# A change to a kernel

A Trainium2 kernel in Tile for eight cores. Each change is traced through the code before it is run; then its result is given, and at the end why.

## The inputs

From the reference program:

~~~python
kernel_name = 'mk_xattn_ffn_d1_seqx_r8_928edb'
~~~

The reference program's inputs, by name, type and shape, before any split over the cores:

~~~text
x: bfloat16 [4, 256, 512]
ctx_4096: bfloat16 [4, 1601, 512]
L0_xattn_Wq: bfloat16 [512, 512]
L0_xattn_Wk: bfloat16 [512, 128]
L0_xattn_Wv: bfloat16 [512, 128]
L0_xattn_Wo: bfloat16 [512, 512]
L0_ffn_gate_w: bfloat16 [16, 512]
L0_ffn_u: bfloat16 [896, 512]
L0_ffn_g: bfloat16 [896, 512]
L0_ffn_d: bfloat16 [512, 896]
~~~

## The kernel

This version passes the check below.

~~~python
import numpy as np
import ml_dtypes
from contextlib import ExitStack
from concourse import mybir
BF = mybir.dt.bfloat16
F32 = mybir.dt.float32
I32 = mybir.dt.int32
ACT = mybir.ActivationFunctionType
ALU = mybir.AluOpType
AX = mybir.AxisListType
NK = 1601
NT = 13
NQ = 64
NCH = 2
def input_shard_spec():
    return {
        "x": (("core_a", "core_b"), "hbm", None),
        "ctx_4096": (("core_a", "core_b"), None, None),
    }
def kernel(tc, ins, outs):
    nc = tc.nc
    x = ins["x"][0]
    ctx = ins["ctx_4096"][0]
    Wq, Wk, Wv, Wo = (ins["L0_xattn_" + n] for n in ("Wq", "Wk", "Wv", "Wo"))
    gw, uw, gg, dw = (ins["L0_ffn_" + n] for n in ("gate_w", "u", "g", "d"))
    out = outs[0]
    mask_np = np.zeros((128, 8), np.float32)
    for g in range(8):
        mask_np[g * 16:(g + 1) * 16, g] = 0.25
    sel_np = np.zeros((16, 896), np.float32)
    for e in range(16):
        sel_np[e, e * 56:(e + 1) * 56] = 0.5
    mask_d = nc.inline_tensor(mask_np, name="c_mask")
    ident_d = nc.inline_tensor(np.eye(128, dtype=np.float32).astype(ml_dtypes.bfloat16), name="c_ident")
    identf_d = nc.inline_tensor(np.eye(64, dtype=np.float32), name="c_identf")
    sel_d = nc.inline_tensor(sel_np.astype(ml_dtypes.bfloat16), name="c_sel")
    with ExitStack() as es:
        cp = es.enter_context(tc.sbuf_pool(name="const", bufs=1))
        wp = es.enter_context(tc.sbuf_pool(name="work", bufs=2))
        ep = es.enter_context(tc.sbuf_pool(name="expp", bufs=3))
        ps = es.enter_context(tc.psum_pool(name="psc", bufs=2))
        pv = es.enter_context(tc.psum_pool(name="ppv", bufs=1))
        pm = es.enter_context(tc.psum_pool(name="pmi", bufs=1))
        x_s = cp.tile([128, 512], BF, name="x_s")
        x_r = cp.tile([64, NCH, 512], BF, name="x_r")
        ctxT = cp.tile([128, 4, 1664], BF, name="ctxT")
        wq_s = cp.tile([128, 4, 512], BF, name="wq_s")
        wqp = cp.tile([128, 4, 4, 8, 16], BF, name="wqp")
        wk_s = cp.tile([128, 4, 128], BF, name="wk_s")
        wv_s = cp.tile([128, 4, 128], BF, name="wv_s")
        wo_s = cp.tile([128, 4, 512], BF, name="wo_s")
        gT = cp.tile([128, 4, 896], BF, name="gT")
        uT = cp.tile([128, 4, 896], BF, name="uT")
        dT = cp.tile([128, 7, 512], BF, name="dT")
        gwT = cp.tile([128, 4, 16], BF, name="gwT")
        mask = cp.tile([128, 8], F32, name="mask")
        ident = cp.tile([128, 128], BF, name="ident")
        identf = cp.tile([64, 64], F32, name="identf")
        sel = cp.tile([16, 896], BF, name="sel")
        kT = cp.tile([128, NT * 128], BF, name="kT")
        vx = cp.tile([128, NT, 8, 17], BF, name="vx")
        qz = cp.tile([128, NCH, 8, 4, NQ], BF, name="qz")
        xn = cp.tile([128, 512], BF, name="xn")
        xnT = cp.tile([128, 4, 128], BF, name="xnT")
        CUT = ((0, 384), (384, 768), (768, 1152), (1152, 1600))
        nc.sync.dma_start(out=x_s[:], in_=x)
        nc.scalar.dma_start(out=wk_s[:], in_=Wk.rearrange("(c p) n -> p c n", p=128))
        nc.scalar.dma_start(out=wq_s[:], in_=Wq.rearrange("(c p) n -> p c n", p=128))
        nc.scalar.dma_start(out=wv_s[:], in_=Wv.rearrange("(c p) n -> p c n", p=128))
        nc.scalar.preload_act_table(ACT.Exp)
        nc.gpsimd.dma_start(out=ident[:], in_=ident_d[:, :])
        nc.gpsimd.dma_start(out=mask[:], in_=mask_d[:, :])
        for a, b in CUT:
            nc.sync.dma_start_transpose(out=ctxT[:, :, a:b], in_=ctx[a:b, :])
        with nc.allow_non_contiguous_dma(reason="one key"):
            nc.gpsimd.dma_start(out=ctxT[:, :, 1600:1601], in_=ctx[1600:1601, :].rearrange("o (c p) -> p c o", p=128))
        nc.gpsimd.dma_start(out=x_r[:], in_=x.rearrange("(c q) n -> q c n", q=NQ))
        nc.gpsimd.dma_start(out=sel[:], in_=sel_d[:, :])
        nc.gpsimd.dma_start(out=identf[:], in_=identf_d[:, :])
        for t in range(2):
            for r2 in range(2):
                nc.gpsimd.dma_start(
                    out=wo_s[:, t * 2 + r2, :],
                    in_=Wo[t * 256:(t + 1) * 256, :].rearrange("(a r d) n -> r a d n", r=2, d=16)[r2],
                )
        nc.sync.dma_start_transpose(out=gwT[:], in_=gw[:, :])
        nc.sync.dma_start_transpose(out=gT[:], in_=gg[:, :])
        nc.sync.dma_start_transpose(out=uT[:], in_=uw[:, :])
        nc.sync.dma_start_transpose(out=dT[:], in_=dw[:, :])
        nc.gpsimd.memset(vx[:], 1.0)
        nc.gpsimd.memset(vx[:, NT - 1], 0.0)
        nc.gpsimd.memset(vx[0:NK - (NT - 1) * 128, NT - 1, :, 16:17], 1.0)
        nc.gpsimd.memset(kT[:, NK:], 0.0)
        es.enter_context(tc.manual_schedule(engines={mybir.EngineType.PE, mybir.EngineType.Activation, mybir.EngineType.DVE}))
        def layernorm(dst, src, p):
            st = wp.tile([p, 6], F32, name="ln_st")
            mv = wp.tile([p, 2], F32, name="ln_mv")
            y = wp.tile([p, 1], F32, name="ln_y")
            a = wp.tile([p, 1], F32, name="ln_a")
            v = wp.tile([p, 1], F32, name="ln_v")
            nc.vector.bn_stats(out=st[:], in_=src)
            nc.vector.bn_aggr(out=mv[:], in_=st[:])
            nc.vector.tensor_scalar(out=v[:], in0=mv[:, 1:2], scalar1=1e-5, scalar2=0.5, op0=ALU.add, op1=ALU.mult)
            nc.vector.tensor_scalar(out=y[:].bitcast(I32), in0=v[:].bitcast(I32), scalar1=-0.5,
                                    scalar2=float(0x5F3759DF - (1 << 22)), op0=ALU.mult, op1=ALU.add)
            for _ in range(2):
                nc.vector.scalar_tensor_tensor(out=a[:], in0=y[:], scalar=v[:], in1=y[:], op0=ALU.mult, op1=ALU.mult)
                nc.vector.scalar_tensor_tensor(out=y[:], in0=a[:], scalar=1.5, in1=y[:], op0=ALU.subtract, op1=ALU.mult)
            nc.vector.tensor_scalar(out=dst, in0=src, scalar1=mv[:, 0:1], scalar2=y[:], op0=ALU.subtract, op1=ALU.mult)
        def qproj(ch, q0):
            qp = pm.tile([128, 512], F32, name="misc")[:, 0:4 * NQ].rearrange("p (r q) -> p r q", r=4)
            for r in range(4):
                for c in range(4):
                    nc.tensor.matmul(qp[:, r, :], wqp[:, c, r].rearrange("p g d -> p (g d)"), xnT[:, c, q0:q0 + NQ],
                                     start=(r == 0 and c == 0), stop=(c == 3), skip_group_check=True)
            return qp
        def qmask(ch, qp, g, eng):
            if eng == "a":
                nc.scalar.mul(qz[:, ch, g], qp, mask[:, g:g + 1])
            else:
                nc.vector.tensor_scalar(out=qz[:, ch, g], in0=qp, scalar1=mask[:, g:g + 1], scalar2=None, op0=ALU.mult)
        def kproj(pool, name, a, b, eng):
            kp = pool.tile([128, 512], F32, name=name)
            for c in range(4):
                nc.tensor.matmul(kp[:, 0:b - a], wk_s[:, c, :], ctxT[:, c, a:b], start=(c == 0), stop=(c == 3))
            eng(kT[:, a:b], kp[:, 0:b - a])
        def vproj(pool, name, t0, t1):
            vp = pool.tile([128, 512], F32, name=name)
            n = min(128, NK - t0 * 128)
            for t in range(t0, t1):
                o = (t - t0) * 128
                for c in range(4):
                    nc.tensor.matmul(vp[0:n, o:o + 128], ctxT[:, c, t * 128:t * 128 + n], wv_s[:, c, :],
                                     start=(t == t0 and c == 0), stop=(c == 3), skip_group_check=True)
            nc.vector.tensor_copy(vx[0:n, t0:t1, :, 0:16],
                                  vp[0:n, 0:(t1 - t0) * 128].rearrange("p (t g d) -> p t g d", t=t1 - t0, g=8))
        layernorm(xn[:], x_s[:], 128)
        for c in range(4):
            src = wq_s[:, c, :].rearrange("p (g r d) -> p r g d", g=8, r=4)
            (nc.scalar.copy if c < 2 else nc.gpsimd.tensor_copy)(wqp[:, c], src)
        kproj(pv, "acc", 0, 384, nc.scalar.copy)
        tp = ps.tile([128, 1536], F32, name="sc")
        tpb = tp[:, 0:256].bitcast(BF)
        for c in range(4):
            nc.tensor.transpose(tpb[:, c * 128:(c + 1) * 128], xn[:, c * 128:(c + 1) * 128], ident[:])
        nc.vector.tensor_copy(xnT[:].rearrange("p c q -> p (c q)"), tpb)
        qp0 = qproj(0, 0)
        for g in range(8):
            qmask(0, qp0, g, "a" if g == 1 else "v")
        vproj(pv, "acc", 0, 3)
        def bg0():
            for i in range(1, 4):
                a, b = i * 384, (i + 1) * 384
                kproj(pm, "misc", a, b, nc.vector.tensor_copy)
                yield
                vproj(pm, "misc", i * 3, i * 3 + 3)
                yield
            kproj(pm, "misc", 1536, NK, nc.vector.tensor_copy)
            vproj(pm, "misc", 12, 13)
            yield
            qp = qproj(1, NQ)
            for g in range(8):
                qmask(1, qp, g, "v")
            yield
        def tail(ch, acc, final):
            nbank = [0]
            cur = [None]
            def bank():
                if not final:
                    return pm.tile([128, 512], F32, name="misc")
                if nbank[0] >= 6:
                    nbank[0] += 1
                    return (pv if nbank[0] == 7 else pm).tile([128, 512], F32, name="acc" if nbank[0] == 7 else "misc")
                if nbank[0] % 3 == 0:
                    cur[0] = ps.tile([128, 1536], F32, name="sc")
                b = cur[0][:, (nbank[0] % 3) * 512:(nbank[0] % 3 + 1) * 512]
                nbank[0] += 1
                return b
            copy2 = nc.scalar.copy if final else nc.vector.tensor_copy
            rd = wp.tile([128, 8, 2, 1], F32, name="rd")
            at = wp.tile([128, 8, 2, 16], BF, name="at")
            accv = acc[:, 0:272].rearrange("p (g r d) -> p g r d", g=8, r=2)
            nc.vector.reciprocal(rd[:], accv[:, :, :, 16:17])
            nc.vector.tensor_tensor(out=at[:], in0=accv[:, :, :, 0:16], in1=rd[:].to_broadcast([128, 8, 2, 16]),
                                    op=ALU.mult)
            if final:
                xp = bank()
                nc.tensor.matmul(xp[0:64, :], ident[0:64, 0:64], x_r[:, ch, :], start=True, stop=False,
                                 skip_group_check=True)
            yield
            yield
            aT = wp.tile([128, 2, 128], BF, name="aT")
            tp = bank()
            tpb = tp[:, 0:128].bitcast(BF)
            for t in range(2):
                nc.tensor.transpose(tpb[:, t * 128:(t + 1) * 128],
                                    at[:, t * 4:(t + 1) * 4].rearrange("p g r d -> p (g r d)"), ident[:])
                copy2(aT[:, t], tpb[:, t * 128:(t + 1) * 128])
            yield
            yield
            if not final:
                xp = bank()
            for k in range(4):
                t, r2 = k // 2, k % 2
                nc.tensor.matmul(xp[0:64, :], aT[:, t, r2 * 64:(r2 + 1) * 64], wo_s[:, k, :],
                                 start=(k == 0 and not final), stop=(k == 3), skip_group_check=True)
            if final:
                x1 = xp[0:64, :]
            else:
                x1t = wp.tile([64, 512], F32, name="x1")
                nc.vector.tensor_tensor(out=x1t[:], in0=xp[0:64, :], in1=x_r[:, ch, :], op=ALU.add)
                x1 = x1t[:]
            x2f = wp.tile([64, 512], F32, name="x2f")
            layernorm(x2f[:], x1, 64)
            if final:
                ob = bank()
                for h in range(2):
                    nc.tensor.matmul(ob[h * 64:h * 64 + 64, 0:256], ident[0:64, 0:64],
                                     x_r[:, ch, h * 256:(h + 1) * 256], start=True, stop=False, skip_group_check=True)
                for k in range(4):
                    t, r2 = k // 2, k % 2
                    for h in range(2):
                        nc.tensor.matmul(ob[h * 64:h * 64 + 64, 0:256], aT[:, t, r2 * 64:(r2 + 1) * 64],
                                         wo_s[:, k, h * 256:(h + 1) * 256], start=False, stop=False,
                                         skip_group_check=True)
            for _ in range(4):
                yield
            x2T = wp.tile([128, 4, 64], BF, name="x2T")
            x2lT = wp.tile([128, 4, 64], BF, name="x2lT")
            tp = bank()
            for c in range(4):
                nc.tensor.transpose(tp[:, c * 64:(c + 1) * 64], x2f[:, c * 128:(c + 1) * 128], identf[:])
            v2, v2l = (w[:].rearrange("p c q -> p (c q)") for w in (x2T, x2lT))
            copy2(v2, tp[:, 0:256])
            nc.vector.tensor_tensor(out=v2l, in0=tp[:, 0:256], in1=v2, op=ALU.subtract)
            yield
            yield
            lp = bank()
            for j, w in enumerate((x2T, x2lT)):
                for c in range(4):
                    nc.tensor.matmul(lp[0:64, 0:16], w[:, c, :], gwT[:, c, :], start=(j == 0 and c == 0),
                                     stop=(j == 1 and c == 3), skip_group_check=True)
            lg = lp[0:64, 0:16]
            m8 = wp.tile([64, 8], F32, name="m8")
            nm = wp.tile([64, 1], F32, name="nm")
            ee = wp.tile([64, 16], F32, name="ee")
            em = wp.tile([64, 16], F32, name="em")
            ws = wp.tile([64, 1], F32, name="ws")
            wb = wp.tile([64, 16], BF, name="wb")
            nc.vector.max(out=m8[:], in_=lg)
            nc.vector.tensor_scalar(out=nm[:], in0=m8[:, 0:1], scalar1=-1.0, scalar2=None, op0=ALU.mult)
            nc.scalar.activation(ee[:], lg, ACT.Exp, bias=nm[:])
            nc.vector.scalar_tensor_tensor(out=em[:], in0=lg, scalar=m8[:, 1:2], in1=ee[:], op0=ALU.is_ge,
                                           op1=ALU.mult, accum_out=ws[:])
            nc.vector.reciprocal(ws[:], ws[:])
            nc.vector.tensor_scalar(out=wb[:], in0=em[:], scalar1=ws[:], scalar2=None, op0=ALU.mult)
            yield
            yield
            def gu(b, o, wt, m0, m1, fst):
                for m in range(m0, m1):
                    for c in range(4):
                        nc.tensor.matmul(b[:, o + (m - m0) * 64:o + (m - m0 + 1) * 64], wt[:, c, m * 128:(m + 1) * 128],
                                         x2T[:, c, :], start=fst, stop=(c == 3), skip_group_check=True)
                        fst = False
            def gatew():
                wtp = bank() if not final else lp
                wtb = wtp[0:16, 64:96].bitcast(BF)
                nc.tensor.transpose(wtb, wb[:], ident[0:64, 0:64])
                wT = wp.tile([16, 64], BF, name="wT")
                copy2(wT[:], wtb)
                return wT
            def gateb(wT):
                wbp = bank()
                for m in range(7):
                    nc.tensor.matmul(wbp[:, m * 64:(m + 1) * 64], sel[:, m * 128:(m + 1) * 128], wT[:],
                                     start=(m == 0), stop=True, skip_group_check=True)
                wB = wp.tile([128, 448], BF, name="wB")
                copy2(wB[:], wbp[:, 0:448])
                return wB
            hT = wp.tile([128, 7, 64], BF, name="hT")
            if final:
                halves = ((0, 4), (4, 7))
                gb = []
                for m0, m1 in halves:
                    b = bank()
                    gu(b, 0, gT, m0, m1, True)
                    gu(b, 256, uT, m0, m1, False)
                    gb.append((b, b))
                    if m0 == 0:
                        wT = gatew()
                wB = gateb(wT)
            else:
                wT = gatew()
                yield
                wB = gateb(wT)
                yield
                halves = ((0, 2), (2, 4), (4, 6), (6, 7))
                gb = [None] * 4
            dp = None
            for i, (m0, m1) in enumerate(halves):
                n = (m1 - m0) * 64
                if final:
                    g_, u_ = gb[i][0][:, 0:n], gb[i][1][:, 256:256 + n]
                else:
                    b = bank()
                    gu(b, 0, gT, m0, m1, True)
                    yield
                    gu(b, 256, uT, m0, m1, False)
                    g_, u_ = b[:, 0:n], b[:, 256:256 + n]
                th = wp.tile([128, 256], F32, name="th")
                uw_ = wp.tile([128, 256], F32, name="uw")
                nc.scalar.activation(th[:, 0:n], g_, ACT.Tanh, scale=0.5)
                nc.vector.tensor_tensor(out=uw_[:, 0:n], in0=u_, in1=wB[:, m0 * 64:m1 * 64], op=ALU.mult)
                nc.vector.scalar_tensor_tensor(out=th[:, 0:n], in0=th[:, 0:n], scalar=1.0, in1=g_,
                                               op0=ALU.add, op1=ALU.mult)
                nc.vector.tensor_tensor(out=hT[:, m0:m1].rearrange("p m q -> p (m q)"), in0=th[:, 0:n],
                                        in1=uw_[:, 0:n], op=ALU.mult)
                if final:
                    for m in range(m0, m1):
                        for h in range(2):
                            nc.tensor.matmul(ob[h * 64:h * 64 + 64, 0:256], hT[:, m, :],
                                             dT[:, m, h * 256:(h + 1) * 256], start=False, stop=(m == 6),
                                             skip_group_check=True)
                else:
                    yield
                    yield
            if not final:
                dp = bank()
                for m in range(7):
                    nc.tensor.matmul(dp[0:64, :], hT[:, m, :], dT[:, m, :], start=(m == 0), stop=(m == 6))
                    if m % 2 == 1:
                        yield
                res = cp.tile([64, 512], BF, name="res0")
                nc.vector.tensor_tensor(out=res[:], in0=dp[0:64, :], in1=x1, op=ALU.add)
                yield
            else:
                res = cp.tile([128, 256], BF, name="res1")
                nc.vector.tensor_copy(res[:, 0:128], ob[:, 0:128])
                nc.scalar.copy(res[:, 128:256], ob[:, 128:256])
            P, F = (128, 256) if final else (64, 512)
            every = cp.tile([P, 8, F], BF, name=f"every{ch}")
            with tc.collective(replica_groups=[list(range(8))], shared_outs=[every[:]], sems=1) as cc:
                (recv,) = cc.sems
                inc = cc.remote_dma_broadcast_einops(every[:], res[:], remote_sem=recv, repeat="R p f -> S p R f")
                cc.wait_inc(recv, inc, acquire=[every[:]])
            ov = out.rearrange("b (h c q) n -> c q (b h) n", h=2, c=NCH)[ch]
            if final:
                nc.sync.dma_start(out=ov[:, :, 0:256], in_=every[0:64])
                nc.scalar.dma_start(out=ov[:, :, 256:512], in_=every[64:128])
            else:
                nc.sync.dma_start(out=ov, in_=every[:])
            yield
        banks = []
        for ch in range(NCH):
            for T in range(4):
                banks += [(ch, 3 * T + j, s) for s in range(4) for j in range(3)]
            banks += [(ch, 12, s) for s in range(4)]
        groups = [banks[i:i + 3] for i in range(0, len(banks), 3)]
        def scores(grp):
            sc = ps.tile([128, 1536], F32, name="sc")
            for k, (ch, t, s) in enumerate(grp):
                nc.tensor.matmul(sc[:, k * 512:(k + 1) * 512], kT[:, t * 128:(t + 1) * 128],
                                 qz[:, ch, 2 * s:2 * s + 2].rearrange("p g r q -> p (g r q)"), start=True, stop=True)
            return sc
        bg = bg0()
        pend = [scores(groups[0]), scores(groups[1])]
        accs = [None, None]
        for i, grp in enumerate(groups):
            sc = pend.pop(0)
            w = len(grp) * 512
            ex = ep.tile([128, 1536], BF, name="ex")
            nc.scalar.activation(ex[:, 0:w], sc[:, 0:w], ACT.Exp)
            if i + 2 < len(groups):
                pend.append(scores(groups[i + 2]))
            for k, (ch, t, s) in enumerate(grp):
                first = accs[ch] is None
                if first:
                    accs[ch] = pv.tile([128, 512], F32, name="acc")
                for j in range(2):
                    for rr in range(2):
                        o = k * 512 + j * 256 + rr * 128
                        a = ((2 * s + j) * 2 + rr) * 17
                        nc.tensor.matmul(accs[ch][:, a:a + 17], ex[:, o:o + 128], vx[:, t, 2 * s + j, :],
                                         start=first, stop=(t == NT - 1), skip_group_check=True)
                        first = False
                if ch == 0 and t == 12 and s == 3:
                    for _ in bg:
                        pass
                    bg = tail(0, accs[0], False)
                    next(bg)
            next(bg, None)
        for _ in bg:
            pass
        for _ in tail(1, accs[1], True):
            pass
~~~

## The check

Each version is built for the chip and then run in the instruction-level simulator with its race detector on. The run must end, and the outputs must be finite and agree with the reference within bounds. A version can fail by a data race, a semaphore race, a deadlock, NaN or inf, wrong values, a read of memory that it has not written, or a refusal by the build. The simulator fills memory that was never written with NaN and refuses most reads of bytes that still belong to an earlier tile. Tile gives a tile its slot at its first write; tiles of one tag take their slots in the order in which the code first writes them, while other ready work may be reordered; a deadlock over slots is found when the kernel is built.

## Change 1, to the kernel above

~~~diff
--- before.py
+++ after.py
@@ -24,16 +24,20 @@
     Wq, Wk, Wv, Wo = (ins["L0_xattn_" + n] for n in ("Wq", "Wk", "Wv", "Wo"))
     gw, uw, gg, dw = (ins["L0_ffn_" + n] for n in ("gate_w", "u", "g", "d"))
     out = outs[0]
-    mask_np = np.zeros((128, 8), np.float32)
-    for g in range(8):
-        mask_np[g * 16:(g + 1) * 16, g] = 0.25
+    ev = np.arange(128)
+    mask_np = np.stack([((ev // 16) % 2 == j) * 0.25 for j in range(2)], 1).astype(np.float32)
     sel_np = np.zeros((16, 896), np.float32)
     for e in range(16):
         sel_np[e, e * 56:(e + 1) * 56] = 0.5
+    den_np = ((ev[:, None] // 32 == ev[None, :] // 32) & (ev[:, None] % 32 == 16)).astype(np.float32)
+    avg_np = (ev[:, None] % 64 == ev[None, :] % 64).astype(np.float32) * 0.5
+    bf = ml_dtypes.bfloat16
     mask_d = nc.inline_tensor(mask_np, name="c_mask")
-    ident_d = nc.inline_tensor(np.eye(128, dtype=np.float32).astype(ml_dtypes.bfloat16), name="c_ident")
-    identf_d = nc.inline_tensor(np.eye(64, dtype=np.float32), name="c_identf")
-    sel_d = nc.inline_tensor(sel_np.astype(ml_dtypes.bfloat16), name="c_sel")
+    ident_d = nc.inline_tensor(np.eye(128, dtype=np.float32).astype(bf), name="c_ident")
+    identf_d = nc.inline_tensor(np.concatenate([np.eye(128, dtype=np.float32), avg_np], 1), name="c_identf")
+    den_d = nc.inline_tensor(den_np.astype(bf), name="c_den")
+    sel_d = nc.inline_tensor(sel_np.astype(bf), name="c_sel")
+    PE, ACTE, DVE = mybir.EngineType.PE, mybir.EngineType.Activation, mybir.EngineType.DVE
     with ExitStack() as es:
         cp = es.enter_context(tc.sbuf_pool(name="const", bufs=1))
         wp = es.enter_context(tc.sbuf_pool(name="work", bufs=2))
@@ -42,83 +46,83 @@
         pv = es.enter_context(tc.psum_pool(name="ppv", bufs=1))
         pm = es.enter_context(tc.psum_pool(name="pmi", bufs=1))
         x_s = cp.tile([128, 512], BF, name="x_s")
-        x_r = cp.tile([64, NCH, 512], BF, name="x_r")
+        x_h = cp.tile([128, NCH, 256], BF, name="x_h")
         ctxT = cp.tile([128, 4, 1664], BF, name="ctxT")
         wq_s = cp.tile([128, 4, 512], BF, name="wq_s")
         wqp = cp.tile([128, 4, 4, 8, 16], BF, name="wqp")
         wk_s = cp.tile([128, 4, 128], BF, name="wk_s")
         wv_s = cp.tile([128, 4, 128], BF, name="wv_s")
-        wo_s = cp.tile([128, 4, 512], BF, name="wo_s")
+        wo_s = cp.tile([128, 2, 4, 512], BF, name="wo_s")
         gT = cp.tile([128, 4, 896], BF, name="gT")
         uT = cp.tile([128, 4, 896], BF, name="uT")
         dT = cp.tile([128, 7, 512], BF, name="dT")
         gwT = cp.tile([128, 4, 16], BF, name="gwT")
-        mask = cp.tile([128, 8], F32, name="mask")
+        mask = cp.tile([128, 2], F32, name="mask")
         ident = cp.tile([128, 128], BF, name="ident")
-        identf = cp.tile([64, 64], F32, name="identf")
+        identf = cp.tile([128, 256], F32, name="identf")
+        den = cp.tile([128, 128], BF, name="den")
         sel = cp.tile([16, 896], BF, name="sel")
         kT = cp.tile([128, NT * 128], BF, name="kT")
-        vx = cp.tile([128, NT, 8, 17], BF, name="vx")
-        qz = cp.tile([128, NCH, 8, 4, NQ], BF, name="qz")
+        vx = cp.tile([128, NT, 8, 32], BF, name="vx")
+        qz = cp.tile([128, NCH, 2, 4, NQ], BF, name="qz")
         xn = cp.tile([128, 512], BF, name="xn")
         xnT = cp.tile([128, 4, 128], BF, name="xnT")
-        CUT = ((0, 384), (384, 768), (768, 1152), (1152, 1600))
+        CUT = ((0, 256), (256, 640), (640, 1152), (1152, 1600))
         nc.sync.dma_start(out=x_s[:], in_=x)
+        nc.scalar.dma_start(out=wq_s[:], in_=Wq.rearrange("(c p) n -> p c n", p=128))
+        nc.sync.dma_start_transpose(out=ctxT[:, :, 0:256], in_=ctx[0:256, :])
         nc.scalar.dma_start(out=wk_s[:], in_=Wk.rearrange("(c p) n -> p c n", p=128))
-        nc.scalar.dma_start(out=wq_s[:], in_=Wq.rearrange("(c p) n -> p c n", p=128))
         nc.scalar.dma_start(out=wv_s[:], in_=Wv.rearrange("(c p) n -> p c n", p=128))
         nc.scalar.preload_act_table(ACT.Exp)
         nc.gpsimd.dma_start(out=ident[:], in_=ident_d[:, :])
         nc.gpsimd.dma_start(out=mask[:], in_=mask_d[:, :])
-        for a, b in CUT:
+        for a, b in CUT[1:]:
             nc.sync.dma_start_transpose(out=ctxT[:, :, a:b], in_=ctx[a:b, :])
+        nc.vector.memset(wo_s[:], 0.0)
+        nc.gpsimd.memset(vx[:, :, :, 16:32], 1.0)
+        nc.gpsimd.memset(kT[:, NK:], 0.0)
+        nc.gpsimd.memset(vx[:, NT - 1], 0.0)
+        nc.gpsimd.memset(vx[0:NK - (NT - 1) * 128, NT - 1, :, 16:32], 1.0)
         with nc.allow_non_contiguous_dma(reason="one key"):
             nc.gpsimd.dma_start(out=ctxT[:, :, 1600:1601], in_=ctx[1600:1601, :].rearrange("o (c p) -> p c o", p=128))
-        nc.gpsimd.dma_start(out=x_r[:], in_=x.rearrange("(c q) n -> q c n", q=NQ))
+        for h in range(2):
+            nc.gpsimd.dma_start(out=x_h[h * 64:(h + 1) * 64],
+                                in_=x[:, h * 256:(h + 1) * 256].rearrange("(c q) n -> q c n", q=NQ))
+        nc.gpsimd.dma_start(out=den[:], in_=den_d[:, :])
+        nc.gpsimd.dma_start(out=identf[:], in_=identf_d[:, :])
         nc.gpsimd.dma_start(out=sel[:], in_=sel_d[:, :])
-        nc.gpsimd.dma_start(out=identf[:], in_=identf_d[:, :])
-        for t in range(2):
-            for r2 in range(2):
+        for g in range(4):
+            for b in range(2):
                 nc.gpsimd.dma_start(
-                    out=wo_s[:, t * 2 + r2, :],
-                    in_=Wo[t * 256:(t + 1) * 256, :].rearrange("(a r d) n -> r a d n", r=2, d=16)[r2],
+                    out=wo_s[g * 32:g * 32 + 16, b],
+                    in_=Wo[(b * 4 + g) * 64:(b * 4 + g + 1) * 64, :].rearrange("(r d) n -> d r n", d=16),
                 )
         nc.sync.dma_start_transpose(out=gwT[:], in_=gw[:, :])
         nc.sync.dma_start_transpose(out=gT[:], in_=gg[:, :])
         nc.sync.dma_start_transpose(out=uT[:], in_=uw[:, :])
         nc.sync.dma_start_transpose(out=dT[:], in_=dw[:, :])
-        nc.gpsimd.memset(vx[:], 1.0)
-        nc.gpsimd.memset(vx[:, NT - 1], 0.0)
-        nc.gpsimd.memset(vx[0:NK - (NT - 1) * 128, NT - 1, :, 16:17], 1.0)
-        nc.gpsimd.memset(kT[:, NK:], 0.0)
-        es.enter_context(tc.manual_schedule(engines={mybir.EngineType.PE, mybir.EngineType.Activation, mybir.EngineType.DVE}))
-        def layernorm(dst, src, p):
-            st = wp.tile([p, 6], F32, name="ln_st")
-            mv = wp.tile([p, 2], F32, name="ln_mv")
-            y = wp.tile([p, 1], F32, name="ln_y")
-            a = wp.tile([p, 1], F32, name="ln_a")
-            v = wp.tile([p, 1], F32, name="ln_v")
-            nc.vector.bn_stats(out=st[:], in_=src)
-            nc.vector.bn_aggr(out=mv[:], in_=st[:])
-            nc.vector.tensor_scalar(out=v[:], in0=mv[:, 1:2], scalar1=1e-5, scalar2=0.5, op0=ALU.add, op1=ALU.mult)
-            nc.vector.tensor_scalar(out=y[:].bitcast(I32), in0=v[:].bitcast(I32), scalar1=-0.5,
+        es.enter_context(tc.manual_schedule(engines={PE, ACTE, DVE}))
+        def rsqrt(y, hv, p):
+            a = wp.tile([128, 1], F32, name="ln_a")
+            nc.vector.tensor_scalar(out=y.bitcast(I32), in0=hv.bitcast(I32), scalar1=-0.5,
                                     scalar2=float(0x5F3759DF - (1 << 22)), op0=ALU.mult, op1=ALU.add)
             for _ in range(2):
-                nc.vector.scalar_tensor_tensor(out=a[:], in0=y[:], scalar=v[:], in1=y[:], op0=ALU.mult, op1=ALU.mult)
-                nc.vector.scalar_tensor_tensor(out=y[:], in0=a[:], scalar=1.5, in1=y[:], op0=ALU.subtract, op1=ALU.mult)
-            nc.vector.tensor_scalar(out=dst, in0=src, scalar1=mv[:, 0:1], scalar2=y[:], op0=ALU.subtract, op1=ALU.mult)
-        def qproj(ch, q0):
-            qp = pm.tile([128, 512], F32, name="misc")[:, 0:4 * NQ].rearrange("p (r q) -> p r q", r=4)
+                nc.vector.scalar_tensor_tensor(out=a[:], in0=y, scalar=hv, in1=y, op0=ALU.mult, op1=ALU.mult)
+                nc.vector.scalar_tensor_tensor(out=y, in0=a[:], scalar=1.5, in1=y, op0=ALU.subtract, op1=ALU.mult)
+        def qproj(ch):
+            qp = pm.tile([128, 512], F32, name="misc")
             for r in range(4):
                 for c in range(4):
-                    nc.tensor.matmul(qp[:, r, :], wqp[:, c, r].rearrange("p g d -> p (g d)"), xnT[:, c, q0:q0 + NQ],
+                    nc.tensor.matmul(qp[:, r * NQ:(r + 1) * NQ], wqp[:, c, r].rearrange("p g d -> p (g d)"),
+                                     xnT[:, c, ch * NQ:(ch + 1) * NQ],
                                      start=(r == 0 and c == 0), stop=(c == 3), skip_group_check=True)
-            return qp
-        def qmask(ch, qp, g, eng):
-            if eng == "a":
-                nc.scalar.mul(qz[:, ch, g], qp, mask[:, g:g + 1])
-            else:
-                nc.vector.tensor_scalar(out=qz[:, ch, g], in0=qp, scalar1=mask[:, g:g + 1], scalar2=None, op0=ALU.mult)
+            for j in range(2):
+                dst = qz[:, ch, j].rearrange("p r q -> p (r q)")
+                if ch == 0 and j == 1:
+                    nc.scalar.mul(dst, qp[:, 0:256], mask[:, j:j + 1])
+                else:
+                    nc.vector.tensor_scalar(out=dst, in0=qp[:, 0:256], scalar1=mask[:, j:j + 1], scalar2=None,
+                                            op0=ALU.mult)
         def kproj(pool, name, a, b, eng):
             kp = pool.tile([128, 512], F32, name=name)
             for c in range(4):
@@ -134,112 +138,142 @@
                                      start=(t == t0 and c == 0), stop=(c == 3), skip_group_check=True)
             nc.vector.tensor_copy(vx[0:n, t0:t1, :, 0:16],
                                   vp[0:n, 0:(t1 - t0) * 128].rearrange("p (t g d) -> p t g d", t=t1 - t0, g=8))
-        layernorm(xn[:], x_s[:], 128)
+        st = wp.tile([128, 6], F32, name="ln_st")
+        mv = wp.tile([128, 2], F32, name="ln_mv")
+        hv = wp.tile([128, 1], F32, name="ln_v")
+        y = wp.tile([128, 1], F32, name="ln_y")
+        nc.vector.bn_stats(out=st[:], in_=x_s[:])
+        nc.vector.bn_aggr(out=mv[:], in_=st[:])
+        nc.vector.tensor_scalar(out=hv[:], in0=mv[:, 1:2], scalar1=1e-5, scalar2=0.5, op0=ALU.add, op1=ALU.mult)
+        rsqrt(y[:], hv[:], 128)
+        nc.vector.tensor_scalar(out=xn[:], in0=x_s[:], scalar1=mv[:, 0:1], scalar2=y[:], op0=ALU.subtract, op1=ALU.mult)
         for c in range(4):
             src = wq_s[:, c, :].rearrange("p (g r d) -> p r g d", g=8, r=4)
             (nc.scalar.copy if c < 2 else nc.gpsimd.tensor_copy)(wqp[:, c], src)
-        kproj(pv, "acc", 0, 384, nc.scalar.copy)
         tp = ps.tile([128, 1536], F32, name="sc")
         tpb = tp[:, 0:256].bitcast(BF)
         for c in range(4):
             nc.tensor.transpose(tpb[:, c * 128:(c + 1) * 128], xn[:, c * 128:(c + 1) * 128], ident[:])
         nc.vector.tensor_copy(xnT[:].rearrange("p c q -> p (c q)"), tpb)
-        qp0 = qproj(0, 0)
-        for g in range(8):
-            qmask(0, qp0, g, "a" if g == 1 else "v")
-        vproj(pv, "acc", 0, 3)
+        kproj(pv, "acc", 0, 256, nc.scalar.copy)
+        qproj(0)
         def bg0():
-            for i in range(1, 4):
-                a, b = i * 384, (i + 1) * 384
-                kproj(pm, "misc", a, b, nc.vector.tensor_copy)
-                yield
-                vproj(pm, "misc", i * 3, i * 3 + 3)
-                yield
-            kproj(pm, "misc", 1536, NK, nc.vector.tensor_copy)
+            kproj(pm, "misc", 256, 640, nc.vector.tensor_copy)
+            yield
+            vproj(pm, "misc", 0, 2)
+            yield
+            vproj(pm, "misc", 2, 5)
+            yield
+            kproj(pm, "misc", 640, 1152, nc.vector.tensor_copy)
+            yield
+            vproj(pm, "misc", 5, 7)
+            yield
+            vproj(pm, "misc", 7, 9)
+            yield
+            kproj(pm, "misc", 1152, NK, nc.vector.tensor_copy)
+            yield
+            vproj(pm, "misc", 9, 11)
+            yield
+            vproj(pm, "misc", 11, 12)
+            yield
             vproj(pm, "misc", 12, 13)
             yield
-            qp = qproj(1, NQ)
-            for g in range(8):
-                qmask(1, qp, g, "v")
+            qproj(1)
             yield
         def tail(ch, acc, final):
             nbank = [0]
             cur = [None]
             def bank():
-                if not final:
+                if not final or nbank[0] >= 6:
                     return pm.tile([128, 512], F32, name="misc")
-                if nbank[0] >= 6:
-                    nbank[0] += 1
-                    return (pv if nbank[0] == 7 else pm).tile([128, 512], F32, name="acc" if nbank[0] == 7 else "misc")
                 if nbank[0] % 3 == 0:
                     cur[0] = ps.tile([128, 1536], F32, name="sc")
                 b = cur[0][:, (nbank[0] % 3) * 512:(nbank[0] % 3 + 1) * 512]
                 nbank[0] += 1
                 return b
             copy2 = nc.scalar.copy if final else nc.vector.tensor_copy
-            rd = wp.tile([128, 8, 2, 1], F32, name="rd")
-            at = wp.tile([128, 8, 2, 16], BF, name="at")
-            accv = acc[:, 0:272].rearrange("p (g r d) -> p g r d", g=8, r=2)
-            nc.vector.reciprocal(rd[:], accv[:, :, :, 16:17])
-            nc.vector.tensor_tensor(out=at[:], in0=accv[:, :, :, 0:16], in1=rd[:].to_broadcast([128, 8, 2, 16]),
-                                    op=ALU.mult)
+            sb = wp.tile([128, 512], BF, name="sb")
+            nc.vector.tensor_copy(sb[:, 0:256], acc[:, 0:256])
+            copy2(sb[:, 256:512], acc[:, 256:512])
             if final:
                 xp = bank()
-                nc.tensor.matmul(xp[0:64, :], ident[0:64, 0:64], x_r[:, ch, :], start=True, stop=False,
+                nc.tensor.matmul(xp[:, 0:256], ident[:], x_h[:, ch, :], start=True, stop=False, skip_group_check=True)
+            if not final:
+                accs_ = wp.tile([128, 512], F32, name="accs")
+                nc.vector.tensor_copy(accs_[:], acc[:])
+                acc = accs_
+                yield
+            sd = bank()
+            aT = wp.tile([128, 2, 4, 64], BF, name="aT")
+            rd = wp.tile([128, 512], F32, name="rd")
+            for b in range(2):
+                o = b * 256
+                nc.tensor.matmul(sd[:, o:o + 256], den[:], sb[:, o:o + 256], start=(b == 0), stop=True,
                                  skip_group_check=True)
-            yield
-            yield
-            aT = wp.tile([128, 2, 128], BF, name="aT")
+            for b in range(2):
+                o = b * 256
+                nc.vector.reciprocal(rd[:, o:o + 256], sd[:, o:o + 256])
+                nc.vector.tensor_tensor(out=aT[:, b].rearrange("p r q -> p (r q)"), in0=acc[:, o:o + 256],
+                                        in1=rd[:, o:o + 256], op=ALU.mult)
+            if not final:
+                yield
+                yield
+                xp = bank()
+                nc.tensor.matmul(xp[:, 0:256], ident[:], x_h[:, ch, :], start=True, stop=False, skip_group_check=True)
+            for b in range(2):
+                for r in range(4):
+                    for h in range(2):
+                        nc.tensor.matmul(xp[h * 64:h * 64 + 64, 0:256], aT[:, b, r, :],
+                                         wo_s[:, b, r, h * 256:(h + 1) * 256], start=False,
+                                         stop=(b == 1 and r == 3), skip_group_check=True)
+            if final:
+                x1 = xp[:, 0:256]
+            else:
+                x1t = wp.tile([128, 256], F32, name="x1")
+                nc.vector.tensor_copy(x1t[:], xp[:, 0:256])
+                x1 = x1t[:]
+            st = wp.tile([128, 6], F32, name="ln_st")
+            mv = wp.tile([128, 2], F32, name="ln_mv")
+            hv = wp.tile([128, 1], F32, name="ln_v")
+            y = wp.tile([128, 1], F32, name="ln_y")
+            nc.vector.bn_stats(out=st[:], in_=x1)
+            nc.vector.bn_aggr(out=mv[:], in_=st[:])
+            nc.vector.scalar_tensor_tensor(out=mv[:, 1:2], in0=mv[:, 0:1], scalar=mv[:, 0:1], in1=mv[:, 1:2],
+                                           op0=ALU.mult, op1=ALU.add)
+            if not final:
+                yield
+                yield
             tp = bank()
-            tpb = tp[:, 0:128].bitcast(BF)
-            for t in range(2):
-                nc.tensor.transpose(tpb[:, t * 128:(t + 1) * 128],
-                                    at[:, t * 4:(t + 1) * 4].rearrange("p g r d -> p (g r d)"), ident[:])
-                copy2(aT[:, t], tpb[:, t * 128:(t + 1) * 128])
-            yield
-            yield
+            ms = tp[:, 256:258]
+            nc.tensor.matmul(ms, identf[:, 128:256], mv[:], start=True, stop=True, skip_group_check=True)
+            m2 = wp.tile([128, 2], F32, name="m2")
+            nc.vector.tensor_copy(m2[:], ms)
+            nc.vector.scalar_tensor_tensor(out=hv[:], in0=m2[:, 0:1], scalar=m2[:, 0:1], in1=m2[:, 1:2],
+                                           op0=ALU.mult, op1=ALU.subtract)
+            nc.vector.tensor_scalar(out=hv[:], in0=hv[:], scalar1=-0.5, scalar2=0.5e-5, op0=ALU.mult, op1=ALU.add)
+            rsqrt(y[:], hv[:], 128)
+            x2f = wp.tile([128, 256], F32, name="x2f")
+            nc.vector.tensor_scalar(out=x2f[:], in0=x1, scalar1=m2[:, 0:1], scalar2=y[:], op0=ALU.subtract,
+                                    op1=ALU.mult)
             if not final:
-                xp = bank()
-            for k in range(4):
-                t, r2 = k // 2, k % 2
-                nc.tensor.matmul(xp[0:64, :], aT[:, t, r2 * 64:(r2 + 1) * 64], wo_s[:, k, :],
-                                 start=(k == 0 and not final), stop=(k == 3), skip_group_check=True)
-            if final:
-                x1 = xp[0:64, :]
-            else:
-                x1t = wp.tile([64, 512], F32, name="x1")
-                nc.vector.tensor_tensor(out=x1t[:], in0=xp[0:64, :], in1=x_r[:, ch, :], op=ALU.add)
-                x1 = x1t[:]
-            x2f = wp.tile([64, 512], F32, name="x2f")
-            layernorm(x2f[:], x1, 64)
-            if final:
-                ob = bank()
-                for h in range(2):
-                    nc.tensor.matmul(ob[h * 64:h * 64 + 64, 0:256], ident[0:64, 0:64],
-                                     x_r[:, ch, h * 256:(h + 1) * 256], start=True, stop=False, skip_group_check=True)
-                for k in range(4):
-                    t, r2 = k // 2, k % 2
-                    for h in range(2):
-                        nc.tensor.matmul(ob[h * 64:h * 64 + 64, 0:256], aT[:, t, r2 * 64:(r2 + 1) * 64],
-                                         wo_s[:, k, h * 256:(h + 1) * 256], start=False, stop=False,
-                                         skip_group_check=True)
-            for _ in range(4):
-                yield
-            x2T = wp.tile([128, 4, 64], BF, name="x2T")
-            x2lT = wp.tile([128, 4, 64], BF, name="x2lT")
-            tp = bank()
-            for c in range(4):
-                nc.tensor.transpose(tp[:, c * 64:(c + 1) * 64], x2f[:, c * 128:(c + 1) * 128], identf[:])
-            v2, v2l = (w[:].rearrange("p c q -> p (c q)") for w in (x2T, x2lT))
+                yield
+                yield
+            x2T = wp.tile([128, 2, 2, 64], BF, name="x2T")
+            x2lT = wp.tile([128, 2, 2, 64], BF, name="x2lT")
+            for c in range(2):
+                nc.tensor.transpose(tp[:, c * 128:(c + 1) * 128], x2f[:, c * 128:(c + 1) * 128], identf[:, 0:128])
+            v2, v2l = (w[:].rearrange("p c h q -> p (c h q)") for w in (x2T, x2lT))
             copy2(v2, tp[:, 0:256])
             nc.vector.tensor_tensor(out=v2l, in0=tp[:, 0:256], in1=v2, op=ALU.subtract)
-            yield
-            yield
+            CH = [(0, 0), (1, 0), (0, 1), (1, 1)]
+            if not final:
+                yield
+                yield
             lp = bank()
             for j, w in enumerate((x2T, x2lT)):
-                for c in range(4):
-                    nc.tensor.matmul(lp[0:64, 0:16], w[:, c, :], gwT[:, c, :], start=(j == 0 and c == 0),
-                                     stop=(j == 1 and c == 3), skip_group_check=True)
+                for k, (c, h) in enumerate(CH):
+                    nc.tensor.matmul(lp[0:64, 0:16], w[:, c, h, :], gwT[:, h * 2 + c, :], start=(j == 0 and k == 0),
+                                     stop=(j == 1 and k == 3), skip_group_check=True)
             lg = lp[0:64, 0:16]
             m8 = wp.tile([64, 8], F32, name="m8")
             nm = wp.tile([64, 1], F32, name="nm")
@@ -254,13 +288,12 @@
                                            op1=ALU.mult, accum_out=ws[:])
             nc.vector.reciprocal(ws[:], ws[:])
             nc.vector.tensor_scalar(out=wb[:], in0=em[:], scalar1=ws[:], scalar2=None, op0=ALU.mult)
-            yield
-            yield
             def gu(b, o, wt, m0, m1, fst):
                 for m in range(m0, m1):
-                    for c in range(4):
-                        nc.tensor.matmul(b[:, o + (m - m0) * 64:o + (m - m0 + 1) * 64], wt[:, c, m * 128:(m + 1) * 128],
-                                         x2T[:, c, :], start=fst, stop=(c == 3), skip_group_check=True)
+                    for k, (c, h) in enumerate(CH):
+                        nc.tensor.matmul(b[:, o + (m - m0) * 64:o + (m - m0 + 1) * 64],
+                                         wt[:, h * 2 + c, m * 128:(m + 1) * 128],
+                                         x2T[:, c, h, :], start=fst, stop=(k == 3), skip_group_check=True)
                         fst = False
             def gatew():
                 wtp = bank() if not final else lp
@@ -278,35 +311,34 @@
                 copy2(wB[:], wbp[:, 0:448])
                 return wB
             hT = wp.tile([128, 7, 64], BF, name="hT")
+            halves = ((0, 4), (4, 7))
+            gb = []
             if final:
-                halves = ((0, 4), (4, 7))
-                gb = []
                 for m0, m1 in halves:
                     b = bank()
                     gu(b, 0, gT, m0, m1, True)
                     gu(b, 256, uT, m0, m1, False)
-                    gb.append((b, b))
+                    gb.append(b)
                     if m0 == 0:
                         wT = gatew()
                 wB = gateb(wT)
             else:
+                yield
+                yield
                 wT = gatew()
                 yield
                 wB = gateb(wT)
                 yield
-                halves = ((0, 2), (2, 4), (4, 6), (6, 7))
-                gb = [None] * 4
-            dp = None
             for i, (m0, m1) in enumerate(halves):
                 n = (m1 - m0) * 64
                 if final:
-                    g_, u_ = gb[i][0][:, 0:n], gb[i][1][:, 256:256 + n]
+                    b = gb[i]
                 else:
                     b = bank()
                     gu(b, 0, gT, m0, m1, True)
                     yield
                     gu(b, 256, uT, m0, m1, False)
-                    g_, u_ = b[:, 0:n], b[:, 256:256 + n]
+                g_, u_ = b[:, 0:n], b[:, 256:256 + n]
                 th = wp.tile([128, 256], F32, name="th")
                 uw_ = wp.tile([128, 256], F32, name="uw")
                 nc.scalar.activation(th[:, 0:n], g_, ACT.Tanh, scale=0.5)
@@ -315,56 +347,46 @@
                                                op0=ALU.add, op1=ALU.mult)
                 nc.vector.tensor_tensor(out=hT[:, m0:m1].rearrange("p m q -> p (m q)"), in0=th[:, 0:n],
                                         in1=uw_[:, 0:n], op=ALU.mult)
-                if final:
-                    for m in range(m0, m1):
-                        for h in range(2):
-                            nc.tensor.matmul(ob[h * 64:h * 64 + 64, 0:256], hT[:, m, :],
-                                             dT[:, m, h * 256:(h + 1) * 256], start=False, stop=(m == 6),
-                                             skip_group_check=True)
-                else:
+                if not final:
                     yield
-                    yield
-            if not final:
-                dp = bank()
-                for m in range(7):
-                    nc.tensor.matmul(dp[0:64, :], hT[:, m, :], dT[:, m, :], start=(m == 0), stop=(m == 6))
-                    if m % 2 == 1:
-                        yield
-                res = cp.tile([64, 512], BF, name="res0")
-                nc.vector.tensor_tensor(out=res[:], in0=dp[0:64, :], in1=x1, op=ALU.add)
-                yield
+            if final:
+                dp = xp[:, 0:256]
             else:
-                res = cp.tile([128, 256], BF, name="res1")
-                nc.vector.tensor_copy(res[:, 0:128], ob[:, 0:128])
-                nc.scalar.copy(res[:, 128:256], ob[:, 128:256])
-            P, F = (128, 256) if final else (64, 512)
-            every = cp.tile([P, 8, F], BF, name=f"every{ch}")
+                yield
+                dp = bank()[:, 0:256]
+            for m in range(7):
+                for h in range(2):
+                    nc.tensor.matmul(dp[h * 64:h * 64 + 64, :], hT[:, m, :], dT[:, m, h * 256:(h + 1) * 256],
+                                     start=(m == 0 and not final), stop=(m == 6), skip_group_check=True)
+            res = cp.tile([128, 256], BF, name=f"res{ch}")
+            if final:
+                nc.vector.tensor_copy(res[:, 0:128], dp[:, 0:128])
+                nc.scalar.copy(res[:, 128:256], dp[:, 128:256])
+            else:
+                nc.vector.tensor_tensor(out=res[:], in0=dp, in1=x1, op=ALU.add)
+            every = cp.tile([128, 8, 256], BF, name=f"every{ch}")
             with tc.collective(replica_groups=[list(range(8))], shared_outs=[every[:]], sems=1) as cc:
                 (recv,) = cc.sems
                 inc = cc.remote_dma_broadcast_einops(every[:], res[:], remote_sem=recv, repeat="R p f -> S p R f")
                 cc.wait_inc(recv, inc, acquire=[every[:]])
             ov = out.rearrange("b (h c q) n -> c q (b h) n", h=2, c=NCH)[ch]
-            if final:
-                nc.sync.dma_start(out=ov[:, :, 0:256], in_=every[0:64])
-                nc.scalar.dma_start(out=ov[:, :, 256:512], in_=every[64:128])
-            else:
-                nc.sync.dma_start(out=ov, in_=every[:])
-            yield
-        banks = []
-        for ch in range(NCH):
-            for T in range(4):
-                banks += [(ch, 3 * T + j, s) for s in range(4) for j in range(3)]
-            banks += [(ch, 12, s) for s in range(4)]
+            nc.sync.dma_start(out=ov[:, :, 0:256], in_=every[0:64])
+            (nc.scalar if final else nc.sync).dma_start(out=ov[:, :, 256:512], in_=every[64:128])
+            yield
+        banks = [(ch, t, s) for ch in range(NCH) for t in range(NT) for s in range(4)]
         groups = [banks[i:i + 3] for i in range(0, len(banks), 3)]
         def scores(grp):
             sc = ps.tile([128, 1536], F32, name="sc")
             for k, (ch, t, s) in enumerate(grp):
-                nc.tensor.matmul(sc[:, k * 512:(k + 1) * 512], kT[:, t * 128:(t + 1) * 128],
-                                 qz[:, ch, 2 * s:2 * s + 2].rearrange("p g r q -> p (g r q)"), start=True, stop=True)
+                p = slice(s * 32, s * 32 + 32)
+                nc.tensor.matmul(sc[:, k * 512:(k + 1) * 512], kT[p, t * 128:(t + 1) * 128],
+                                 qz[p, ch].rearrange("p j r q -> p (j r q)"), start=True, stop=True)
             return sc
         bg = bg0()
         pend = [scores(groups[0]), scores(groups[1])]
         accs = [None, None]
+        next(bg)
+        next(bg)
         for i, grp in enumerate(groups):
             sc = pend.pop(0)
             w = len(grp) * 512
@@ -372,18 +394,17 @@
             nc.scalar.activation(ex[:, 0:w], sc[:, 0:w], ACT.Exp)
             if i + 2 < len(groups):
                 pend.append(scores(groups[i + 2]))
+            new = None
             for k, (ch, t, s) in enumerate(grp):
-                first = accs[ch] is None
-                if first:
+                if accs[ch] is None:
                     accs[ch] = pv.tile([128, 512], F32, name="acc")
                 for j in range(2):
-                    for rr in range(2):
-                        o = k * 512 + j * 256 + rr * 128
-                        a = ((2 * s + j) * 2 + rr) * 17
-                        nc.tensor.matmul(accs[ch][:, a:a + 17], ex[:, o:o + 128], vx[:, t, 2 * s + j, :],
-                                         start=first, stop=(t == NT - 1), skip_group_check=True)
-                        first = False
-                if ch == 0 and t == 12 and s == 3:
+                    g = 2 * s + j
+                    p = (g % 4) * 32
+                    nc.tensor.matmul(accs[ch][p:p + 32, (g // 4) * 256:(g // 4 + 1) * 256], vx[:, t, g, :],
+                                     ex[:, k * 512 + j * 256:k * 512 + j * 256 + 256],
+                                     start=(t == 0 and g < 4), stop=(t == NT - 1), skip_group_check=True)
+                if ch == 0 and t == NT - 1 and s == 3:
                     for _ in bg:
                         pass
                     bg = tail(0, accs[0], False)
~~~

### Trace

1. Hunks in order.
- Constants: `mask_np` becomes [128,2]. `den_np` and `avg_np` are new, and `identf_d` is now [128,256] fp32.
- Tiles: `x_r` becomes `x_h` [128,2,256]. `wo_s` is [128,2,4,512], `vx` has 32 columns per head, and `qz` is [128,2,2,4,64].
- Loads: `CUT` changes, `wo_s` is memset and loaded by eight DMAs, and the memsets of `vx` move and change.
- `rsqrt`, `qproj` and the first layernorm are rewritten. `bg0` has eleven yields.
- `tail` gets new softmax division, output projection, split layernorm, transposes, gate, FFN and output store.
- `scores` contracts over 32 partitions, and the accumulation puts heads on column quadrants. Two `next(bg)` calls run before the loop.

2. Constants. `mask[:, j]` is 0.25 where (partition//16)%2 == j, so `qz[:, ch, j]` keeps heads of parity j. `kT[p, ...]` with p = 32s..32s+31 holds heads 2s and 2s+1, and the zeros of the other parity remove the other head. Columns j*256+r*64+q therefore hold head g = 2s+j. That agrees with `ex[:, k*512 + j*256 : ...+256]` paired with `vx[:, t, g, :]`.

3. Are the operands of `scores` legal? The stationary is [32,128] at partitions 0, 32, 64 or 96, and the moving operand is [32,512] at the same partitions. The output is one full bank. The Trainium skill (TensorE page) gives 0/32/64/96 as tile positions that follow the operands' start partitions. Different row tiles of one tiling mode must not write one bank and quadrant at once. Within a group each k has its own bank of `sc`, and reuse of a slot comes after the Exp that read it, which needed the earlier matmuls complete. No two row tiles meet in a bank.

4. `vx` contents. Columns 16:32 get 1.0 for all tiles, then tile 12 gets 0.0, then rows 0:65 of columns 16:32 get 1.0 (1601-1536 = 65). `vproj` fills 0:16. Rows 65..127 of tile 12 stay zero against exp(0) = 1 from the zeroed `kT[:, NK:]`. All 32 columns of every head are written, and overlapping writes on one tile are tracked.

5. Accumulation flags. At t=0, g=0..3 go to partitions 0, 32, 64, 96, columns 0:256, with start true; each clears one quadrant of the bank. g=4..7 follow with start false into columns 256:512 of the same quadrants, where the bits are clear, so they overwrite. The order s=0,1 then 2,3 guarantees this even though group 0 ends at s=2 and group 1 begins at s=3. At t=1 all bits are set and data add. At t=12 nothing clears. For ch=1, group 17 is (0,12,3),(1,0,0),(1,0,1), and its new tile starts the same way.

6. Does that new `acc` deadlock on a `pv` pool of one slot? In group 17, k=0 ends with `bg = tail(0, ...)` and `next(bg)`. That first segment copies `acc` to `sb`, then to `accs_`, and sets `acc = accs_` before its yield. Every reader of the old tile is traced before k=1 writes the new one, so the slot comes free.

7. Background order for keys. `kproj(pv, "acc", 0, 256, ...)` covers t=0,1. Groups 0 and 1 are banks 0..5, so t=0,1. Both early nexts deliver keys 256:640 and V tiles 0,1. At i=0, `scores(groups[2])` uses t=1,2: present. Group 6 at i=4 needs t=5; keys 640:1152 come after i=1. Group 12 at i=10 needs t=9; 1152:1601 (449 columns) comes after i=4. Group 17 at i=15 needs `qproj(1)`; that is the eleventh segment, run after i=8.

8. Background order for V. i=2 uses t=1,2, and `vproj(...,2,5)` ran after i=0. t=5 is first used at i=6, and its projection runs after i=2. t=7 is used at i=9, ready after 3; t=9 at i=12, ready after 5; t=12 at i=16, ready after 7. No missing writer exists. Pieces are at most three tiles, 384 columns, and 512 columns for keys; each fits a bank.

9. Division. `den` picks row 16 of each 32 block, so `sd` broadcasts the denominator across its block. `start=(b == 0)` clears all four quadrants, and b=1 overwrites columns 256:512. The denominator goes through bf16, an error of at most a few tenths of a percent, about that of the bf16 `aT`. The bounds are unseen, but this is no larger than existing rounding. Rows 16..31 of `aT` are near 1 and finite, and the matching `wo_s` rows are zero from the memset.

10. `wo_s` mapping. Row 32g+d, block b, r reads Wo row (4b+g)*64+r*16+d, which is head (4b+g)*4+r. `wqp` uses "(g r d)", the same order. `aT[:, b, r, :]` has head 4b+g in quadrant g, matching `(g // 4) * 256`.

11. Residual. `x_h[h*64+q, ch, n]` = x[ch*64+q, h*256+n]. The identity matmul starts `xp` over 128 partitions; the halves at partitions 0 and 64 add with start false. Both halves use the same row tile and differ in column tile, which the PSUM page allows in one bank.

12. Layernorm on halves. `mv[:,1:2]` becomes var+mean². The averaging matrix gives half the sum of rows q and q+64. Then hv = m² - E, times -0.5, plus 0.5e-5: half of (var+eps). Two Newton steps flip the sign twice, so y is positive. The names `st`, `mv`, `hv`, `y` are local to `tail` and assigned before use.

13. Transposes. `x2f` [128,256] in two chunks gives column c*128+h*64+q of feature h*256+c*128+p. `gwT[:, h*2+c]` and `wt[:, h*2+c, ...]` match. `ms` in columns 256:258 of the same bank is copied to `m2` before `x2f` exists, so cleared bits there do no harm.

14. Banks in the final tail: xp, sd, tp in one `sc` tile; lp and two FFN banks in the second; `gateb` takes `misc`. That is 6+1, and `acc` keeps its own. `dp = xp[:, 0:256]` continues with start false on set bits, after `x2f` read it; the sum is x1 plus FFN. `lp` is reused for the weight transpose only after `wb`, which depends on the last read of `lg`.

15. Non-final tail with one `misc` slot: sd, xp, tp, lp, wtp, wbp, two b, dp. Each is fully read in code before the next is written; `x1t` saves xp. No circular wait forms.

16. Two engines on one bank: in the final tail DVE and ACT each read half of `acc` to write the `sb` halves, and `dp` likewise for `res`. They read slices of one tile, and same-bank pairs of two engines within a tensor are serialised. Each vector instruction with two tensors takes at most one from PSUM: acc with `rd`, dp with `x1t`, tp with `v2`.

17. Output. `every{ch}` [128,8,256] now serves both chunks; rows 0:64 go to columns 0:256 and rows 64:128 to 256:512, as `ov` orders them. Each collective has its own semaphore. SBUF growth is small: 4 KiB for `wo_s`, 3 KiB for `vx`, minus 6 KiB for `qz`, plus a few KiB of work tiles.

18. Weighing. No fault was found. The riskiest new access is the quadrant-packed accumulator, closed by `start=(t == 0 and g < 4)`. What remains is builder acceptance of start partition 96, which the Trainium skill allows, and the bf16 denominator. The forecast is a pass.

Verdict before the run: it passes the check (chance of passing: 82 in 100).

### Result

The version passed the check.

## Why change 1 passed

A near version read memory that it had not written, or went out of bounds:

~~~text
concourse.bass_interp.WorkerFailure: Worker process crashed during simulation: 1 (exit code 1), 2 (exit code 1), 3 (exit code 1), 4 (exit code 1), 5 (exit code 1), 6 (exit code 1), 7 (exit code 1), 8 (exit code 1)
Worker 1 raised RuntimeError: Attempt to read data for sbuf tensor kT_129 (id: 23) accessed memory that's uninitialized
(The other workers' errors are in this exception's `raised`, and on stderr.)
~~~

From that version to this one:

~~~diff
--- before.py
+++ after.py
@@ -159,7 +159,7 @@
         qproj(0)
         def bg0():
+            kproj(pm, "misc", 256, 640, nc.vector.tensor_copy)
+            yield
             vproj(pm, "misc", 0, 2)
-            yield
-            kproj(pm, "misc", 256, 640, nc.vector.tensor_copy)
             yield
             vproj(pm, "misc", 2, 5)
@@ -387,4 +387,5 @@
         accs = [None, None]
         next(bg)
+        next(bg)
         for i, grp in enumerate(groups):
             sc = pend.pop(0)
~~~

The easiest place to break is the order of the key projections against the scores. Before the first `next(bg)` the only key projection into `kT` is `kproj(pv, "acc", 0, 256, ...)`, enough for key tiles 0 and 1, which `groups[0]` and `groups[1]` use. The new `banks` order puts (0,1,2), (0,1,3), (0,2,0) in `groups[2]`, and trip i=0 issues `scores(groups[2])` before its closing `next(bg, None)`. That read covers `kT` columns 256:384.

The first generator segment, `kproj(pm, "misc", 256, 640, ...)`, run by the first `next(bg)`, writes those columns in time. The second `next(bg)` runs `vproj(pm, "misc", 0, 2)`, which trip 0 needs for `vx[:, 0]`.

The near version had `vproj` first and a single `next(bg)`. Its key projection therefore came only at the end of trip 0, after the scores that read it. Its message, a read of uninitialized `kT_129`, names that tensor; the exact matmul is likely the third one of `groups[2]`, with t=2.

The rule comes from the code's order and the check: Tile can order a read only behind a write already traced. Later segments stay ahead: keys 640:1152 come after i=1 and are first read at i=4, and keys 1152:1601 come after i=4 and are first read at i=10.

The trace in hindsight. Step 7 decided it: it set each key projection against the trip whose scores first read it, and placed 256:640 before the loop. Step 8 did the same for V. The result settles two doubts left open in step 18: the builder accepts operands and outputs that start at partition 96, and the bf16 denominator stays within the simulator check's bounds. It settles neither for the chip. The trace did not name the exact failure that one fewer `next(bg)` in the other order would give, but its counts cover it.

To carry over. When a producer is split into generator segments that run between loop trips and the consumer is issued two groups ahead, list for each segment the trip after which it runs and the first trip that issues a read of its columns, including what must run before trip 0.
